# A change to a kernel

A Trainium2 kernel in raw Bass. Each change is traced through the code before it is run; then its result is given, and at the end why.

## The inputs

From the reference program:

~~~python
kernel_name = 'mk_gnn_preln_d4_gnn_r8_60ff62'
~~~

The reference program's inputs, by name, type and shape:

~~~text
x: float32 [6250, 160]
src: int32 [100000]
dst: int32 [100000]
edge_attr_10: float32 [100000, 10]
edge_attr_16: float32 [100000, 16]
edge_attr_3: float32 [100000, 3]
edge_attr_4: float32 [100000, 4]
edge_attr_64: float32 [100000, 64]
edge_attr_8: float32 [100000, 8]
node_vec1: float32 [6250, 1]
node_vec1_n2: float32 [6250, 1]
node_vec1_n3: float32 [6250, 1]
L0_gnn_Wfc1: float32 [16, 64]
L0_gnn_Wfc2: float32 [64, 192]
L0_gnn_Wsc0: float32 [64, 64]
L0_gnn_Wsc1: float32 [32, 32]
L0_gnn_Wl1_0: float32 [64, 64]
L0_gnn_Wl1_1: float32 [32, 32]
L0_gnn_Wl2_s: float32 [96, 64]
L0_gnn_Wl2_v: float32 [96, 32]
L0_gnn_Wa: float32 [96, 1]
L1_gnn_Ws_sc_a: float32 [64, 64]
L1_gnn_Wv_sc_a: float32 [32, 32]
L1_gnn_Ws_sc_c: float32 [64, 64]
L1_gnn_Wv_sc_c: float32 [32, 32]
L1_gnn_Ws_l1_a: float32 [64, 64]
L1_gnn_Wv_l1_a: float32 [32, 32]
L1_gnn_Ws_l1_c: float32 [64, 64]
L1_gnn_Wv_l1_c: float32 [32, 32]
L1_gnn_W_fc1: float32 [10, 100]
L1_gnn_W_fc2: float32 [100, 192]
L1_gnn_Ws_l2_a: float32 [96, 96]
L1_gnn_Wv_l2_a: float32 [96, 96]
L1_gnn_Ws_l2_c: float32 [96, 96]
L1_gnn_Wv_l2_c: float32 [96, 96]
L1_gnn_Ws_l3: float32 [96, 64]
L1_gnn_Wv_l3: float32 [96, 32]
L2_gnn_W_skip0: float32 [64, 96]
L2_gnn_W_skip1: float32 [32, 32]
L2_gnn_W_nl0: float32 [64, 64]
L2_gnn_W_nl1: float32 [32, 32]
L2_gnn_W_fc1: float32 [64, 64]
L2_gnn_W_fc2: float32 [64, 224]
L2_gnn_W_out_s: float32 [96, 96]
L2_gnn_W_out_v: float32 [128, 32]
L3_gnn_Wsc0: float32 [64, 64]
L3_gnn_Wsc1: float32 [32, 32]
L3_gnn_Wl1_0: float32 [64, 64]
L3_gnn_Wl1_1: float32 [32, 32]
L3_gnn_Wfc1: float32 [8, 64]
L3_gnn_Wfc2: float32 [64, 64]
L3_gnn_Wfc3: float32 [64, 192]
L3_gnn_Wl2_s: float32 [96, 64]
L3_gnn_Wl2_v: float32 [96, 32]
L3_gnn_Wa: float32 [96, 1]
~~~

## The kernel

This version passes the check below. Parts that the changes do not touch are left out, as marked.

~~~python
from contextlib import ExitStack
import concourse.bass as bass
from concourse import mybir
ALU = mybir.AluOpType
ACT = mybir.ActivationFunctionType
F32 = mybir.dt.float32
I32 = mybir.dt.int32
I16 = mybir.dt.int16
AX_X = mybir.AxisListType.X
N, E, D = 6250, 100000, 160
S, V = 64, 32
P = 128
# ... lines 13 to 18 left out
TILES = (E + (NT - 1) * (P - 1) + 2 * P - 1) // P
PAIRS = -(-((TILES + 1) // 2) // 8) * 8
QUADS = PAIRS // 2
ITERS = PAIRS // 8
MIXED = -(-(NT - 1) // 16)
WHOLE = ITERS - MIXED
ROWS_WHOLE, ROWS_MIXED = 32, 64
# ... lines 26 to 30 left out
HC = 4
RING = 4
# ... lines 33 to 42 left out
LAYERS = [
    dict(aw=385, xw=450, col=ROW_D["a16"], by_act=1, wn=192, rows=ROW_D, nout=161),
    dict(aw=384, xw=450, col=ROW_D["a10"], by_act=1, wn=192, rows=ROW_D, nout=320),
    dict(aw=480, xw=544, col=ROW_S["a64"], by_act=3, wn=224, rows=ROW_S, nout=192),
    dict(aw=384, xw=450, col=ROW_D["a8"], by_act=2, wn=192, rows=ROW_D, nout=161),
]
VM0, COUNT, CROSS = 96, 384, 384
PAIR_STEP = ROW_D["w"]
PAIR_ROWS = PAIR_STEP + ROW_D["sh"]
NC_IDENT, NC_TRI, NC_IOTA, NC_ONES, NC_BUCKET, NC_STEP = 0, 128, 256, 384, 512, 512 + NT
STEPC = -(-PAIRS // P)
# ... lines 54 to 67 left out
def gnn_kernel(nc, A, out):
    with ExitStack() as ctx:
        sem = lambda name: ctx.enter_context(nc.semaphore(name))
        rows_d = nc.dram_tensor("rows_by_dst", (SLOTS, ROW_D["w"]), F32).ap()
        rows_s = nc.dram_tensor("rows_by_src", (SLOTS, ROW_S["w"]), F32).ap()
        table = nc.dram_tensor("node_table", (NT * P, D), F32).ap()
# ... lines 74 to 76 left out
        arena = ctx.enter_context(nc.sbuf_tensor("arena", [P, TOTAL], F32))
        top = [0]
        def cut(*shape):
            n = 1
            for s in shape:
                n *= s
            off = top[0]
            top[0] += n
            assert top[0] <= TOTAL, (top[0], TOTAL)
            v = arena[:, off:off + n]
            if len(shape) == 2:
                v = v.rearrange("p (a b) -> p a b", b=shape[1])
            elif len(shape) == 3:
                v = v.rearrange("p (a b c) -> p a b c", b=shape[1], c=shape[2])
            elif len(shape) == 4:
                v = v.rearrange("p (a b c d) -> p a b c d", b=shape[1], c=shape[2], d=shape[3])
            return v
# ... lines 94 to 96 left out
        iota = const[:, NC_IOTA:NC_IOTA + P]
# ... lines 98 to 106 left out
        pair_rows = [cut((STEPC + 1) * P).bitcast(I16) for _ in range(2)]
# ... lines 108 to 143 left out
        for L, c in enumerate(LAYERS):
# ... lines 145 to 147 left out
            b["agg"] = cut(NT, c["aw"])
            b["w1"] = {0: lambda: cut(128), 1: lambda: cut(2, 100), 2: lambda: cut(64), 3: lambda: cut(128)}[L]()
            b["w2"] = cut(c["wn"] if L == 1 else 2 * c["wn"])
# ... lines 151 to 153 left out
            b["pv"] = cut(384 if L == 1 else 192)
            b["oa"] = cut(c["nout"])
            b["om"] = cut(3, c["nout"])
            if L == 2:
# ... lines 158 to 171 stand in the diff
            b["hT"] = [cut(4 if L == 1 else 2, P) for _ in range(2)]
            if L == 3:
                b["h1T"] = [cut(2, P) for _ in range(2)]
            top[0] = rings
            b["h"] = [cut(D) for _ in range(2)]
            b["hTs"] = [cut(P) for _ in range(2)]
            b["hTv"] = [cut(P) for _ in range(2)]
            b["u"] = [cut(352) for _ in range(2)]
            b["utmp"] = [cut(320) for _ in range(2)]
            b["sk"] = [cut(192) for _ in range(2)]
            b["scal"] = [cut(8) for _ in range(2)]
            top[0] = rings
            b["_pad"] = cut(2 * D + 4 * P + 2 * 352 + 2 * 320 + 2 * 192 + 16)
# ... lines 185 to 204 left out
        bank = ctx.enter_context(nc.psum_tensor("bank", [P, 8, 512], F32))
# ... lines 206 to 217 left out
        half_sum = sem("half_sum")
# ... lines 219 to 233 left out
        pool_steps = sem("pool_steps")
        rows_in = [sem(f"rows_in{i}") for i in range(4)]
        gath_in = [sem(f"gath_in{i}") for i in range(4)]
        prod_free = sem("prod_free")
        turned, turned_sb, hidden1, hidden1_sb, hidden2, hidden_sb = (
            sem(n) for n in ("turned", "turned_sb", "hidden1", "hidden1_sb", "hidden2", "hidden_sb"))
        e_scaled, dot_step = sem("e_scaled"), sem("dot_step")
        w_ready, first_products, copies_done, x_ready = sem("w_ready"), sem("first_products"), sem("copies_done"), sem("x_ready")
        sums_ready, summed = sem("sums_ready"), sem("summed")
# ... lines 243 to 338 left out
        tile_at = lambda t: bass.ds(X0 + t * D, D)
        x_tile = lambda t: arena[:, tile_at(t)]
        def agg_tile(L, t):
            return arena[:, bass.ds(B[L]["agg_off"] + t * LAYERS[L]["aw"], LAYERS[L]["aw"])]
        def out_count(upto, s):
            tiles = NT - NT // 2 if s == 0 else NT // 2
            return sum(16 * tiles * (2 if L == 2 else 1) for L in range(upto))
        def rows_base(L, q):
            return L * (MIXED * ROWS_MIXED + WHOLE * ROWS_WHOLE + (ROWS_WHOLE if q < 2 else 0))
        def whole_base(L, q):
            return rows_base(L, q) + MIXED * ROWS_MIXED
        def tile_of(L, j, g):
            return pair_rows[1 if L == 2 else 0][0:1, bass.ds(j + g * (STEPC * P), 1)]
# ... lines 352 to 358 stand in the diff
        mask_off = sq_off + NT
        ln_rstd_off = mask_off + 2 * NT + 3 * NT
        ln_bias_off = ln_rstd_off + NT
        def arena_col(off, t):
            return arena[:, off + t:off + t + 1] if isinstance(t, int) else arena[:, bass.ds(t + off, 1)]
        @block.sync
        def _(sp):
            sp.dma_start(const, A["consts"]).then_inc(const_in, 16)
            full = (NT - 1) * P
            def load_index(idx, name, landed):
                sp.dma_start(idx[:, 0:EM], A[name][0:REST].rearrange("(p c) -> p c", c=EM)).then_inc(landed, 16)
                with nc.allow_non_contiguous_dma(reason="the last columns, one index per partition"):
                    sp.dma_start(idx[:, EM:EM + 1], A[name][REST:REST + P].rearrange("(p o) -> p o", o=1)).then_inc(landed, 16)
                    sp.dma_start(idx[0:NLAST, EM + 1:EM + 2], A[name][REST + P:E].rearrange("(p o) -> p o", o=1)).then_inc(landed, 16)
# ... lines 373 to 400 left out
            def turn_buckets(o):
# ... lines 402 to 405 left out
                sp.dma_start(pair_rows[o][0:1, :], pairs_dram[o:o + 1, :]).then_inc(step_in, 16)
# ... lines 407 to 409 left out
            def load_payload(r, s):
# ... lines 411 to 413 left out
                col = r * (RING * HC) + HC * s
# ... lines 415 to 420 left out
                sp.dma_start(pay_s[s][:, :, 64:PAY_W], tail[:, bass.ds(col, HC), :]).then_inc(payload_in[s], 16)
# ... lines 422 to 428 left out
            for L, c in enumerate(LAYERS):
# ... lines 430 to 441 left out
                def store(t, s, k):
                    sp.wait_ge(u_ready, k + 2)
                    sp.dma_start(table[bass.ds(t * P, P), :], b["u"][s][:, 0:D]).then_inc(table_out[s], 16)
                    if L == 2:
                        sp.dma_start(skip_dram[bass.ds(t * P, P), :], b["u"][s][:, 160:352]).then_inc(table_out[s], 16)
# ... lines 447 to 475 left out
                def rows_free(k):
                    sp.wait_ge(x_ready, k)
                    sp.wait_ge(copies_done, k)
                def load_pair(s, v, tile):
                    sp.dma_start(b["rows"][s][:, 2 * v:2 * v + 2, :].rearrange("p u w -> p (u w)"),
                                 R[bass.ds(tile * P, 2 * P), :].rearrange("(p u) w -> p (u w)", u=2)).then_inc(rows_in[s], 16)
                def load_tile(s, u, tile):
# ... lines 483 to 489 stand in the diff
                                if mixed:
                                    load_tile(s, 2 * v + g, tile)
                                else:
# ... lines 493 to 497 left out
                load_iteration(0, first_round(L, "edges") if L == 0 else None, mixed=True)
                with sp.Fori(1, MIXED) as i:
                    load_iteration(i, payload(i), mixed=True)
                if moving:
                    with sp.Fori(MIXED, moving) as i:
                        load_iteration(i, payload(i))
# ... lines 504 to 510 stand in the diff
                    load_round(first_round(L, "post"))
                stage(sp, stage_of(L, 3))
                if L < 2:
                    load_rounds(first_round(L, "post") + 1, IN_POST[L])
                if L == 2:
                    def fetch(t, s, k):
                        if k is not None:
                            sp.wait_ge(o_y, k)
                        sp.dma_start(b["sk"][s], skip_dram[bass.ds(t * P, P), :]).then_inc(skip_in[s], 16)
                    fetch(0, 0, None)
                    fetch(1, 1, None)
                    with sp.Fori(0, NT // 2 - 1) as i:
# ... lines 523 to 535 left out
        def _(pool):
# ... lines 537 to 540 left out
            def scatter_rows(i, s):
                pool.wait_ge(payload_ready, i * 2 + (s + 1))
                pool.sem_inc(pool_steps, 1)
                for j in range(CC):
                    pool.indirect_dma_start(
                        out=rows_d, out_offset=bass.IndirectOffsetOnAxis(ap=adr[s][:, j:j + 1], axis=0),
                        in_=pay_d[s][:, j, :], in_offset=None).then_inc(scattered[s], 16)
            def scatter_rest():
                pool.wait_ge(rest_in, 16 * 8)
                pool.sem_inc(pool_steps, 1)
                pool.wait_ge(rest_ready, 1)
                pool.sem_inc(pool_steps, 1)
                for j, n in ((0, P), (1, NLAST)):
                    pool.indirect_dma_start(
                        out=rows_d, out_offset=bass.IndirectOffsetOnAxis(ap=addr_d[0:n, EM + j:EM + j + 1], axis=0),
                        in_=pay_rest[0:n, j, :], in_offset=None).then_inc(rest_scattered, 16)
            def send(s, j, r):
# ... lines 558 to 561 left out
                if j == 0:
                    pool.wait_ge(payload_in[s], r * 32 + (48 if last else 32))
                    pool.sem_inc(pool_steps, 1)
                w = ROW_S["w"]
                pool.indirect_dma_start(
                    out=rows_s, out_offset=bass.IndirectOffsetOnAxis(ap=pay_s[s].bitcast(I32)[0:n, j, w:w + 1], axis=0),
                    in_=pay_s[s][0:n, j, 0:w], in_offset=None).then_inc(sent[s], 16)
# ... lines 569 to 578 left out
            for L, c in enumerate(LAYERS):
# ... lines 580 to 585 left out
                if L == 0:
                    pool.wait_ge(prefilled_d, 16 * -(-(SLOTS // P) // 51))
                    pool.sem_inc(pool_steps, 1)
# ... lines 589 to 607 left out
                def gather(rs, q, s, k_rows, k_free):
                    pool.wait_ge(rows_in[q], k_rows)
                    pool.sem_inc(pool_steps, 1)
                    pool.wait_ge(prod_free, k_free)
                    pool.sem_inc(pool_steps, 1)
                    for g in range(2):
                        u = 2 * (rs % 2) + g
                        col = c["rows"]["idx"]
                        pool.indirect_dma_start(
# ... lines 617 to 625 stand in the diff
                moving = IN_EDGES[L] if L < 2 else 0
                whole_rows = lambda i: lambda q: i * ROWS_WHOLE + (whole_base(L, q) + ROWS_WHOLE * (1 - MIXED))
                with pool.Fori(0, MIXED) as i:
                    gather_iteration(i, i + first_round(L, "edges") if moving else None,
                                     lambda q: i * ROWS_MIXED + (rows_base(L, q) + ROWS_MIXED))
                if moving:
                    with pool.Fori(MIXED, moving) as i:
# ... lines 633 to 639 stand in the diff
                if L == 2:
                    def take(t, s, k):
                        pool.wait_ge(agg_T, k)
                        pool.tensor_copy(b["aggS"][s], agg_tile(L, t)).then_inc(agg_st, 1)
                    with pool.Fori(0, NT // 2) as i:
# ... lines 645 to 649 left out
        def _(act):
            act.wait_ge(const_in, 16)
            def load_chunk(k, s):
                for name, st in (("edge_attr_16", st16), ("edge_attr_10", st10), ("edge_attr_8", st8), ("edge_attr_4", st4)):
                    w = A[name].shape[1]
                    act.dma_start(st[s].rearrange("p c w -> p (c w)"),
                                  A[name][0:REST, :].rearrange("(p c) w -> p (c w)", c=EM)[:, bass.ds(k * (CC * w), CC * w)]).then_inc(stage_in[s], 16)
            def fill(i, s, more=True):
# ... lines 658 to 671 left out
                act.activation(pay_[:, :, r["sh"]:r["sh"] + 4], st4[s], ACT.Copy).then_inc(payload_ready, 1)
# ... lines 673 to 692 left out
            for L, c in enumerate(LAYERS):
# ... lines 694 to 706 left out
                act.activation(ln_rstd, ln_sq, ACT.Sqrt, bias=eps, scale=1.0 / D).then_inc(ln_b, 1)
# ... lines 708 to 711 left out
                def normed(t, s, k):
                    act.wait_ge(hT_ready, k)
                    act.activation(b["h"][s], x_tile(t), ACT.Relu, bias=arena_col(ln_bias_off, t),
                                   scale=arena_col(ln_rstd_off, t)).then_inc(h_ready, 1)
                def second(t, s, k):
                    act.wait_ge(f_ready, k)
                    act.activation(b["utmp"][s], bank[:, f_bank(L, s) + 1, 0:320], ACT.Copy, scale=arena_col(nv_off + NT, t)).then_inc(f_tmp, 1)
                NB = NT * L
                if L == 0:
# ... lines 721 to 723 left out
                    act.activation(pay_rest[:, :, r["dl"]:r["dl"] + 1], low_d[:, EM:EM + 2].rearrange("p (c o) -> p c o", o=1), ACT.Copy).then_inc(rest_ready, 1)
# ... lines 725 to 747 left out
                def act_turn(par, kt):
                    act.wait_ge(turned, kt)
                    rowsn, cols = (ROW_S["w"], 512) if L == 2 else (PAIR_ROWS, 256)
                    act.activation(b["tT"][par][0:rowsn, :, :], bank[0:rowsn, 0, 0:cols].rearrange("p (a b) -> p a b", b=P),
                                   ACT.Copy).then_inc(turned_sb, 1)
                def act_hidden(par, kh):
                    act.wait_ge(hidden1, kh)
                    if L == 0:
                        act.activation(b["hT"][par], bank[:, 1, 0:256].rearrange("p (a b) -> p a b", b=P), ACT.Silu, scale=0.25).then_inc(hidden_sb, 1)
                    elif L == 1:
                        act.activation(b["hT"][par][0:100, :, :], bank[0:100, 1, :].rearrange("p (a b) -> p a b", b=P), ACT.Silu).then_inc(hidden_sb, 1)
                    elif L == 2:
                        act.activation(b["hT"][par], bank[:, 1, 0:256].rearrange("p (a b) -> p a b", b=P), ACT.Relu).then_inc(hidden_sb, 1)
                    else:
                        act.activation(b["h1T"][par], bank[:, 1, 0:256].rearrange("p (a b) -> p a b", b=P), ACT.Gelu_apprx_tanh,
                                       scale=8.0 ** -0.5).then_inc(hidden1_sb, 1)
                def act_hidden2(par, kh):
                    act.wait_ge(hidden2, kh)
                    act.activation(b["hT"][par], bank[:, 1, 256:512].rearrange("p (a b) -> p a b", b=P), ACT.Gelu_apprx_tanh,
# ... lines 767 to 782 stand in the diff
                    act.wait_ge(first_products, kp)
                    s, q = n % 2, (n // 2) % 4
                    for g in range(2):
                        for m in range(3 - by_act, 3):
                            sh = c["rows"]["sh"] + m + (0 if L == 2 else 1)
                            v = VM0 + 96 * m
# ... lines 789 to 813 stand in the diff
                    act.activation(b["aggS"][s], agg_tile(L, t), ACT.Copy, scale=arena_col(recip_off, t) if L == 0 else 1.0).then_inc(agg_st, 1)
                def after(t, s, k):
                    if L == 1:
                        act.wait_ge(o_ready, k)
                        act.activation(b["utmp"][s][:, 0:160], bank[:, 4 + s, 160:320], ACT.Copy, scale=arena_col(mask_off + NT, t)).then_inc(o_tmp, 1)
# ... lines 819 to 842 left out
        def _(pe):
            pe.sem_inc(hT_ready, 2)
            pe.sem_inc(agg_T, 2)
# ... lines 846 to 855 left out
            for L, c in enumerate(LAYERS):
# ... lines 857 to 894 left out
                with pe.Fori(0, NT // 2) as i:
                    for s in range(2):
                        turn_h(1 - s, i * 2 + (NB + s + 2))
                        mix(s, i * 2 + (NB + s + 1), i * 2 + (NB + s + 1))
                        if L in SPIN_PRE:
                            spin(2, 1, SPIN_PRE[L])
# ... lines 901 to 907 stand in the diff
                        pe.wait_ge(turned_sb, k_bank)
                    rows = b["rows"][q]
                    if L == 2:
                        for u in range(4):
                            ins = pe.transpose(bank[0:ROW_S["w"], 0, P * u:P * u + P], rows[:, u, :], ident)
                    else:
                        flat = rows.rearrange("p a b -> p (a b)")
                        for v in range(2):
                            ins = pe.transpose(bank[0:PAIR_ROWS, 0, P * v:P * v + P],
                                               flat[:, 2 * PAIR_STEP * v:2 * PAIR_STEP * v + PAIR_ROWS], ident)
                    ins.then_inc(turned, 1)
                def first_layer(par, k_turned, k_bank):
                    pe.wait_ge(turned_sb, k_turned)
                    if k_bank is not None:
                        pe.wait_ge(hidden_sb, k_bank)
                    tT = b["tT"][par]
                    if L == 2:
                        for g in range(2):
                            ins = pe.matmul(bank[64 * g:64 * g + 64, 1, 0:256], b["w1"][0:ROW_S["w"], :],
                                            tT[0:ROW_S["w"], g:4:2, :], start=True, stop=True, tile_position=(0, 64 * g))
                    elif L == 1:
                        for u in range(4):
                            ins = pe.matmul(bank[0:100, 1, P * u:P * u + P], b["w1"][0:PAIR_ROWS, u % 2, :],
                                            tT[0:PAIR_ROWS, u // 2, :], start=True, stop=True)
                    else:
                        ins = pe.matmul(bank[:, 1, 0:256], b["w1"][0:PAIR_ROWS, :], tT[0:PAIR_ROWS, :, :], start=True, stop=True)
                    ins.then_inc(hidden1, 1)
                def second_layer(par, k):
                    pe.wait_ge(hidden1_sb, k)
                    for v in range(2):
                        ins = pe.matmul(bank[:, 1, 256 + P * v:256 + P * v + P], b["wmid"], b["h1T"][par][:, v, :], start=True, stop=True)
                    ins.then_inc(hidden2, 1)
                def edge_weights(rp, par, s, k_hidden, k_free):
                    pe.wait_ge(hidden_sb, k_hidden)
                    pe.wait_ge(prod_free, k_free)
                    if L == 1:
                        for g in range(2):
                            ins = pe.matmul(bank[:, 2 + s, wn * g:wn * g + wn], b["hT"][par][0:100, 2 * rp + g, :], b["w2"][0:100, :],
                                            start=True, stop=True)
# ... lines 947 to 962 stand in the diff
                first_layer(0, QB + 1, QB if L else None)
# ... lines 964 to 984 stand in the diff
                spin(0, 5)
                stage(pe, stage_of(L, 3))
                def turn_sums(s, k):
                    pe.wait_ge(agg_st, k)
                    a = b["aggS"][s]
                    if L == 2:
                        pe.transpose(bank[0:96, 2 * s, 0:P], a[:, CROSS:CROSS + 96], ident)
# ... lines 992 to 1023 left out
        def _(dve):
# ... lines 1025 to 1028 left out
            dve.sem_inc(x_ready, 8)
            dve.sem_inc(copies_done, 8)
            dve.sem_inc(prod_free, 4)
            dve.sem_inc(summed, 2)
            dve.sem_inc(u_ready, 2)
            dve.sem_inc(node_x, 2)
# ... lines 1035 to 1043 left out
                ins = dve.tensor_scalar(blank[:, :, r["idx"]:r["idx"] + 1].bitcast(I32), iota[:, 0:n].rearrange("p (c o) -> p c o", o=1),
                                        row, 29.0, ALU.add, ALU.mult)
# ... lines 1046 to 1095 left out
            for o, (idx, addr, low, landed) in enumerate(((idx_d, addr_d, low_d, idx_in), (idx_s, addr_s, low_s, idx_s_in))):
# ... lines 1097 to 1101 left out
                if o == 0:
                    dve.drain().then_inc(bucket_ready, 1)
                    dve.sem_inc(low_ready, 1)
                n0 = step.n
                def count(k, buf):
                    dve.tensor_scalar(buf[:, 0:EC], bucket[:, 0:EC], bval(k), 0.0, ALU.is_equal, ALU.add,
                                      accum_out=totals[:, bass.ds(k, 1)]).then_inc(dve_step, 1)
# ... lines 1109 to 1135 left out
                dve.sem_inc(done, 1)
                def chunk_slots(k, s):
# ... lines 1138 to 1143 left out
                    dve.tensor_tensor(hot[:, :, 1:CC + 1], bucket[:, cols].unsqueeze(1).to_broadcast([P, NT, CC]),
                                      bucket_p.unsqueeze(2).to_broadcast([P, NT, CC]), ALU.is_equal).then_inc(done, 1)
# ... lines 1146 to 1151 left out
                    with nc.allow_low_precision(reason="one whole number and zeros: exact"):
                        dve.tensor_reduce(ad, own.rearrange("p k c -> p c k"), AX_X, ALU.add).then_inc(done, 1)
# ... lines 1154 to 1165 left out
            dve.tensor_reduce(vec_norm[:, 0, :], vec_sq, AX_X, ALU.add).then_inc(vec_summed, 1)
# ... lines 1167 to 1178 left out
            half = (NT + 1) // 2
# ... lines 1180 to 1187 left out
            for L, c in enumerate(LAYERS):
                b = B[L]
                xw, wn = c["xw"], c["wn"]
# ... lines 1191 to 1251 left out
                if L:
                    dve.wait_ge(ln_b, 2 * L)
                    dve.tensor_reduce(ln_sq, sq3d, AX_X, ALU.add).then_inc(ln_a, 1)
# ... lines 1255 to 1266 left out
                def finish(t, s, k, kout, ks):
# ... lines 1268 to 1282 left out
                    if L in (1, 2):
                        dve.tensor_copy(agg_tile(L, t), tri[:, 0:1].to_broadcast([P, c["aw"]]))
# ... lines 1285 to 1288 left out
                    finish(t, t % 2, NB + t + 1, out_count(L, t % 2) if L else None, t + 1)
                with dve.Fori(0, NT // 2 - 1) as i:
                    for s in range(2):
                        evacuate(1 - s, i * 2 + (NB + s + 4))
# ... lines 1293 to 1334 stand in the diff
                        n = 3 - c["by_act"]
# ... lines 1336 to 1359 stand in the diff
                            add(r % 2, load(0), k_sums, k_prev)
                        else:
                            tiles = load(0), load(1)
                            dve.wait_ge(summed, k_prev)
                            add_both(r % 2, tiles, k_sums, half + (r + 1))
# ... lines 1365 to 1371 stand in the diff
                    iteration(i)
                stage(dve, stage_of(L, 3))
                if L == 0:
                    counts = b["agg"][:, :, COUNT]
# ... lines 1376 to 1383 left out
                def result(t, s, k, ks, kk, k_skip):
# ... lines 1385 to 1398 left out
                    if L == 2:
# ... lines 1400 to 1404 left out
                        dve.tensor_tensor(u[:, 256:352].rearrange("p (v m) -> p v m", m=3), u[:, 96:192].rearrange("p (v m) -> p v m", m=3),
                                          gt[:, 64:96].unsqueeze(2).to_broadcast([P, 32, 3]), ALU.mult).then_inc(dve_step, 1)
# ... lines 1407 to 1433 left out
~~~

## The check

Each version is built for the chip and then run in the instruction-level simulator with its race detector on. The run must end, and the outputs must be finite and agree with the reference within bounds. A version can fail by a data race, a semaphore race, a deadlock, NaN or inf, wrong values, a read of memory that it has not written, or a refusal by the build. The simulator fills memory that was never written with NaN and refuses most reads of bytes that still belong to an earlier tile.

## Change 1, to the kernel above

~~~diff
--- before.py
+++ after.py
@@ -158,14 +158,14 @@
                 b["oc"] = cut(c["nout"])
             rings = top[0]
             b["rows"] = [cut(4, c["rows"]["w"]) for _ in range(4)]
-            b["gath"] = [cut(2, D) for _ in range(4)]
-            b["X"] = [cut(2, c["xw"]) for _ in range(2)]
-            b["S"] = [cut(2, P) for _ in range(2)]
-            b["esh"] = [cut(2, 3, V) for _ in range(2)]
-            b["dot"] = [cut(2, V) for _ in range(2)]
+            at_once = 4 if L == 2 else 2
+            b["gath"] = [cut(at_once, D) for _ in range(4)]
+            b["X"] = [cut(at_once, c["xw"]) for _ in range(2)]
+            b["S"] = [cut(at_once, P) for _ in range(2)]
+            b["esh"] = [cut(at_once, 3, V) for _ in range(2)]
+            b["dot"] = [cut(at_once, V) for _ in range(2)]
             if L == 2:
-                b["cA"], b["cB"] = ([cut(2, 3, V) for _ in range(4)] for _ in range(2))
-                b["cC"] = [cut(2, 3, V) for _ in range(2)]
+                b["cA"], b["cB"], b["cC"] = ([cut(4, 3, V) for _ in range(2)] for _ in range(3))
             else:
                 b["E0"] = [cut(2, D) for _ in range(4)]
             b["tT"] = [cut(4 if L == 2 else 2, P) for _ in range(2)]
@@ -352,7 +352,14 @@
         def bucket_of(L, j, g):
             return pair_rows[1 if L == 2 else 0][0:1, bass.ds(j + (STEPC + 1 + g * STEPC) * P, 1)]
         def gath_base(L, s):
-            return L * (2 * ITERS + (1 if s == 0 else 0))
+            return sum(64 * ITERS + (0 if s else 64 if l == 2 else 32) for l in range(L))
+        def unit_base(L):
+            return sum((QUADS if l == 2 else PAIRS) + 1 for l in range(L))
+        def sum_bank(L, s, g=0):
+            if L == 2:
+                return bank[:, 6 + (g or s), 0:LAYERS[L]["aw"]]
+            return bank[:, 4 + 2 * s + g, 0:LAYERS[L]["aw"]]
+        quad_weights = lambda s: bank[:, 2 + 2 * s:4 + 2 * s, :].rearrange("p g (v w) -> p v g w", v=2)
         nv_off = X0 + NT * D
         recip_off = nv_off + 3 * NT
         sq_off = recip_off + NT
@@ -483,7 +490,7 @@
                     sp.dma_start(b["rows"][s][:, u, :], R[bass.ds(tile * P, P), :]).then_inc(rows_in[s], 16)
                 def load_iteration(i, r, mixed=False):
                     for s in range(4):
-                        rows_free(i * 8 + ((PAIRS + 1) * L + 2 * s + 2))
+                        rows_free(i * 4 + (unit_base(L) + s + 5) if L == 2 else i * 8 + (unit_base(L) + 2 * s + 2))
                         for v in range(2):
                             for g in range(2 if mixed else 1):
                                 tile = sp.value_load(tile_of(L, i * 8 + (2 * s + v), g), min_val=0, max_val=2 * PAIRS - 1 if mixed else 2 * PAIRS - 2)
@@ -504,7 +511,7 @@
                 with sp.Fori(max(MIXED, moving), ITERS) as i:
                     load_iteration(i, None)
                 for s in range(2):
-                    rows_free((PAIRS + 1) * L + 2 * (QUADS + s) + 2)
+                    rows_free(unit_base(L) + QUADS + s + 5 if L == 2 else unit_base(L) + 2 * (QUADS + s) + 2)
                     for v in range(2):
                         load_pair(s, v, 2 * PAIRS + 4 * s + 2 * v)
                 if L < 2:
@@ -617,9 +624,24 @@
                             out=b["gath"][s][:, g, :], out_offset=None, in_=table,
                             in_offset=bass.IndirectOffsetOnAxis(ap=b["rows"][q].bitcast(I32)[:, u, col:col + 1], axis=0),
                         ).then_inc(gath_in[s], 16)
+                def gather_quad(q, k_rows, k_free):
+                    pool.wait_ge(rows_in[q], k_rows)
+                    pool.sem_inc(pool_steps, 1)
+                    pool.wait_ge(prod_free, k_free)
+                    pool.sem_inc(pool_steps, 1)
+                    col = c["rows"]["idx"]
+                    for u in range(4):
+                        pool.indirect_dma_start(
+                            out=b["gath"][q][:, u, :], out_offset=None, in_=table,
+                            in_offset=bass.IndirectOffsetOnAxis(ap=b["rows"][q].bitcast(I32)[:, u, col:col + 1], axis=0),
+                        ).then_inc(gath_in[q], 16)
                 def gather_iteration(i, r, rows_of):
+                    if L == 2:
+                        for q in range(4):
+                            gather_quad(q, rows_of(q), i * 4 + (unit_base(L) + q + 1))
+                        return
                     for k in range(8):
-                        gather(k, k // 2, k % 4, rows_of(k // 2), i * 8 + ((PAIRS + 1) * L + k + 1))
+                        gather(k, k // 2, k % 4, rows_of(k // 2), i * 8 + (unit_base(L) + k + 1))
                         if r is not None:
                             for j in range(HC // 2):
                                 send(k // 2, HC // 2 * (k % 2) + j, r)
@@ -633,7 +655,11 @@
                         gather_iteration(i, i + first_round(L, "edges"), whole_rows(i))
                 with pool.Fori(max(MIXED, moving), ITERS) as i:
                     gather_iteration(i, None, whole_rows(i))
-                gather(0, 0, 0, whole_base(L, 0) + ROWS_WHOLE * (WHOLE + 1), (PAIRS + 1) * L + PAIRS + 1)
+                last_rows = whole_base(L, 0) + ROWS_WHOLE * (WHOLE + 1)
+                if L == 2:
+                    gather_quad(0, last_rows, unit_base(L) + QUADS + 1)
+                else:
+                    gather(0, 0, 0, last_rows, unit_base(L) + PAIRS + 1)
                 stage(pool, stage_of(L, 3))
                 if L < 2:
                     send_rounds(first_round(L, "post"), IN_POST[L])
@@ -767,16 +793,21 @@
                                    scale=0.125).then_inc(hidden_sb, 1)
                 def act_scale(n, i):
                     gs, q = n % 4, (n // 2) % 4
-                    act.wait_ge(gath_in[gs], i * 64 + 32 * (gath_base(L, gs) + 1 + n // 4))
+                    act.wait_ge(gath_in[gs], i * 64 + (gath_base(L, gs) + 32 * (1 + n // 4)))
                     sh = c["rows"]["sh"]
                     for g in range(2):
-                        G = b["gath"][gs][:, g, :]
-                        col = lambda m: b["rows"][q][:, 2 * (n % 2) + g, sh + m:sh + m + 1]
-                        if L == 2:
-                            act.activation(b["cA"][gs][:, g, 2, :], G[:, 64:96], ACT.Copy, scale=col(1))
-                            ins = act.activation(b["cB"][gs][:, g, 0, :], G[:, 128:160], ACT.Copy, scale=col(1))
-                        else:
-                            ins = act.activation(b["E0"][gs][:, g, :], G, ACT.Copy, scale=col(0))
+                        ins = act.activation(b["E0"][gs][:, g, :], b["gath"][gs][:, g, :], ACT.Copy,
+                                             scale=b["rows"][q][:, 2 * (n % 2) + g, sh:sh + 1])
+                    ins.then_inc(e_scaled, 1)
+                def act_scale_quad(q, i, k_free):
+                    s, gs = q % 2, q % 4
+                    act.wait_ge(gath_in[gs], i * 64 + (gath_base(L, gs) + 64 * (1 + q // 4)))
+                    act.wait_ge(prod_free, k_free)
+                    sh = c["rows"]["sh"]
+                    for u in range(4):
+                        G, col = b["gath"][gs][:, u, :], b["rows"][gs][:, u, sh + 1:sh + 2]
+                        act.activation(b["cA"][s][:, u, 2, :], G[:, 64:96], ACT.Copy, scale=col)
+                        ins = act.activation(b["cB"][s][:, u, 0, :], G[:, 128:160], ACT.Copy, scale=col)
                     ins.then_inc(e_scaled, 1)
                 by_act = c["by_act"]
                 def act_last(n, kp):
@@ -789,25 +820,43 @@
                             ins = act.activation(b["X"][s][:, g, v:v + 64], b["X"][s][:, g, c["xw"] - 64:c["xw"]], ACT.Copy,
                                                  scale=b["rows"][q][:, 2 * (n % 2) + g, sh:sh + 1])
                     ins.then_inc(copies_done, 1)
-                QB, PB = (QUADS + 2) * L, (PAIRS + 1) * L
+                def act_last_quad(q, k):
+                    act.wait_ge(first_products, k)
+                    X = b["X"][q % 2]
+                    for u in range(4):
+                        for m in range(3):
+                            sh, v = c["rows"]["sh"] + m, VM0 + 96 * m
+                            ins = act.activation(X[:, u, v:v + 64], X[:, u, c["xw"] - 64:c["xw"]], ACT.Copy, scale=b["rows"][q][:, u, sh:sh + 1])
+                    ins.then_inc(copies_done, 1)
+                QB, PB = (QUADS + 2) * L, unit_base(L)
                 act_turn(0, QB + 1)
                 act_turn(1, QB + 2)
                 act_hidden(0, QB + 1)
                 if L == 3:
                     act_hidden2(0, 1)
                 act_hidden(1, QB + 2)
-                act_scale(0, 0)
-                with act.Fori(0, ITERS) as i:
-                    for q in range(4):
-                        act_last(2 * q, i * 8 + (PB + 2 * q + 1))
-                        act_scale(2 * q + 1, i)
-                        act_turn(q % 2, i * 4 + (QB + q + 3))
-                        if L == 3:
-                            act_hidden2((q + 1) % 2, i * 4 + (q + 2))
-                        act_last(2 * q + 1, i * 8 + (PB + 2 * q + 2))
-                        act_scale(2 * q + 2, i)
-                        act_hidden(q % 2, i * 4 + (QB + q + 3))
-                act_last(0, PB + PAIRS + 1)
+                if L == 2:
+                    act_scale_quad(0, 0, PB + 3)
+                    with act.Fori(0, ITERS) as i:
+                        for q in range(4):
+                            act_last_quad(q, i * 4 + (PB + q + 1))
+                            act_turn(q % 2, i * 4 + (QB + q + 3))
+                            act_scale_quad(q + 1, i, i * 4 + (PB + q + 4))
+                            act_hidden(q % 2, i * 4 + (QB + q + 3))
+                    act_last_quad(0, PB + QUADS + 1)
+                else:
+                    act_scale(0, 0)
+                    with act.Fori(0, ITERS) as i:
+                        for q in range(4):
+                            act_last(2 * q, i * 8 + (PB + 2 * q + 1))
+                            act_scale(2 * q + 1, i)
+                            act_turn(q % 2, i * 4 + (QB + q + 3))
+                            if L == 3:
+                                act_hidden2((q + 1) % 2, i * 4 + (q + 2))
+                            act_last(2 * q + 1, i * 8 + (PB + 2 * q + 2))
+                            act_scale(2 * q + 2, i)
+                            act_hidden(q % 2, i * 4 + (QB + q + 3))
+                    act_last(0, PB + PAIRS + 1)
                 stage(act, stage_of(L, 3))
                 def take(t, s, k):
                     act.wait_ge(agg_T, k)
@@ -901,7 +950,7 @@
                 mix(0, NB + NT, NB + NT)
                 stage(pe, stage_of(L, 2))
                 wn = c["wn"]
-                QB, PB = (QUADS + 2) * L, (PAIRS + 1) * L
+                QB, PB = (QUADS + 2) * L, unit_base(L)
                 def turn(q, par, k_rows, k_bank):
                     pe.wait_ge(rows_in[q], k_rows)
                     if k_bank is not None:
@@ -947,16 +996,23 @@
                     else:
                         ins = pe.matmul(bank[:, 2 + s, 0:2 * wn], b["hT"][par][:, rp, :], b["w2"], start=True, stop=True)
                     ins.then_inc(w_ready, 1)
-                def sums(s, k_x, k_free, mixed):
+                def quad_edge_weights(par, k_hidden, k_free):
+                    pe.wait_ge(hidden_sb, k_hidden)
+                    pe.wait_ge(prod_free, k_free)
+                    for v in range(2):
+                        for g in range(2):
+                            half = slice(64 * g, 64 * g + 64)
+                            ins = pe.matmul(quad_weights(par)[:, v, g, 0:wn], b["hT"][par][half, v, :], b["w2"][half, wn * g:wn * g + wn],
+                                            start=True, stop=True, tile_position=(64 * g, 0))
+                    ins.then_inc(w_ready, 1)
+                def sums(s, j, k_x, k_free, mixed):
                     pe.wait_ge(x_ready, k_x + 8)
                     pe.wait_ge(copies_done, k_x + 8)
                     pe.wait_ge(summed, k_free)
-                    X, Sx = b["X"][s], b["S"][s]
                     for g in range(2):
-                        if mixed:
-                            ins = pe.matmul(bank[:, 4 + 2 * s + g, 0:c["aw"]], Sx[:, g, :], X[:, g, 0:c["aw"]], start=True, stop=True)
-                        else:
-                            ins = pe.matmul(bank[:, 4 + 2 * s, 0:c["aw"]], Sx[:, g, :], X[:, g, 0:c["aw"]], start=g == 0, stop=g == 1)
+                        u = 2 * j + g if L == 2 else g
+                        to = sum_bank(L, s if L != 2 else 0 if mixed else j, g if mixed else 0)
+                        ins = pe.matmul(to, b["S"][s][:, u, :], b["X"][s][:, u, 0:c["aw"]], start=mixed or g == 0, stop=mixed or g == 1)
                     ins.then_inc(sums_ready, 1)
                 turn(0, 0, rows_base(L, 0) + ROWS_MIXED, QB if L else None)
                 turn(1, 1, rows_base(L, 1) + ROWS_MIXED, QB + 1)
@@ -964,21 +1020,34 @@
                 if L == 3:
                     second_layer(0, 1)
                 first_layer(1, QB + 2, QB + 1)
-                edge_weights(0, 0, 0, QB + 1, PB + 3)
+                if L == 2:
+                    quad_edge_weights(0, QB + 1, PB + 3)
+                else:
+                    edge_weights(0, 0, 0, QB + 1, PB + 3)
                 def edge_iteration(i, rows_of, mixed=False):
                     for q in range(4):
                         nq = (q + 2) % 4
+                        if L == 2:
+                            quad_edge_weights((q + 1) % 2, i * 4 + (QB + q + 2), i * 4 + (PB + q + 4))
+                            turn(nq, q % 2, rows_of(nq, 0 if q < 2 else 1), i * 4 + (QB + q + 2))
+                            k = i * 8 + (PAIRS * L + 2 * q + (2 if mixed else 1))
+                            sums(q % 2, 0, i * 4 + (PB + q + 1), k, mixed)
+                            first_layer(q % 2, i * 4 + (QB + q + 3), i * 4 + (QB + q + 2))
+                            sums(q % 2, 1, i * 4 + (PB + q + 1), k + 1, mixed)
+                            continue
                         turn(nq, q % 2, rows_of(nq, 0 if q < 2 else 1), i * 4 + (QB + q + 2))
                         if L == 3:
                             second_layer((q + 1) % 2, i * 4 + (q + 2))
                         edge_weights(1, q % 2, 1, i * 4 + (QB + q + 1), i * 8 + (PB + 2 * q + 4))
-                        sums(0, i * 8 + (PB + 2 * q + 1), i * 8 + (PAIRS * L + 2 * q + 1), mixed)
+                        sums(0, 0, i * 8 + (PB + 2 * q + 1), i * 8 + (PAIRS * L + 2 * q + 1), mixed)
                         first_layer(q % 2, i * 4 + (QB + q + 3), i * 4 + (QB + q + 2))
                         edge_weights(0, (q + 1) % 2, 0, i * 4 + (QB + q + 2), i * 8 + (PB + 2 * q + 5))
-                        sums(1, i * 8 + (PB + 2 * q + 2), i * 8 + (PAIRS * L + 2 * q + 2), mixed)
+                        sums(1, 0, i * 8 + (PB + 2 * q + 2), i * 8 + (PAIRS * L + 2 * q + 2), mixed)
                 with pe.Fori(0, MIXED - 1) as i:
                     edge_iteration(i, lambda q, later: i * ROWS_MIXED + (rows_base(L, q) + ROWS_MIXED * (1 + later)), mixed=True)
                 edge_iteration(MIXED - 1, lambda q, later: whole_base(L, q) + ROWS_WHOLE * later, mixed=True)
+                if L == 2:
+                    pe.wait_ge(summed, PAIRS * L + 8 * MIXED + 2)
                 with pe.Fori(MIXED, ITERS) as i:
                     edge_iteration(i, lambda q, later: i * ROWS_WHOLE + (whole_base(L, q) + ROWS_WHOLE * (1 + later - MIXED)))
                 pe.wait_ge(turned_sb, QB + QUADS + 2)
@@ -1293,42 +1362,31 @@
                         finish(i * 2 + (s + 2), s, i * 2 + (NB + s + 3), i * per + (out_count(L, s) + per), i * 2 + (s + 3))
                 finish(NT - 1, 0, NB + NT, out_count(L, 0) + per * (NT // 2), NT)
                 stage(dve, stage_of(L, 2))
-                QB, PB = (QUADS + 2) * L, (PAIRS + 1) * L
+                QB, PB = (QUADS + 2) * L, unit_base(L)
                 rw = c["rows"]
                 def products(rp, q, gs, s, k_gath, k):
                     dve.wait_ge(gath_in[gs], k_gath)
                     X, G, esh, dot = b["X"][s], b["gath"][gs], b["esh"][s], b["dot"][s]
-                    E0 = G if L == 2 else b["E0"][gs]
+                    E0 = b["E0"][gs]
                     W = bank[:, 2 + s, 0:2 * wn].rearrange("p (g w) -> p g w", w=wn)
                     rows, onehot = b["rows"][q][:, 2 * rp:2 * rp + 2, :], b["S"][s]
-                    sh1 = rw["sh"] + (0 if L == 2 else 1)
+                    sh1 = rw["sh"] + 1
                     sh = lambda m, n, w: rows[:, :, sh1 + m:sh1 + m + n].unsqueeze(3).to_broadcast([P, 2, n, w])
                     by_m = lambda a: a.rearrange("p g (m v) -> p g m v", m=3)
                     w_m = lambda o: W[:, :, o:o + V].unsqueeze(2).to_broadcast([P, 2, 3, V])
                     e1 = by_m(G[:, :, 64:160])
-                    ins = dve.tensor_tensor(esh, e1, sh(0, 3, V), ALU.mult)
-                    if L == 2:
-                        cA, cB = b["cA"][gs], b["cB"][gs]
-                        dve.tensor_tensor(cA[:, :, 0:2, :], e1[:, :, 1:3, :], sh(2, 2, V), ALU.mult)
-                        ins = dve.tensor_tensor(cB[:, :, 1:3, :], e1[:, :, 0:2, :], sh(2, 2, V), ALU.mult)
-                    ins.then_inc(dot_step, 1)
+                    dve.tensor_tensor(esh, e1, sh(0, 3, V), ALU.mult).then_inc(dot_step, 1)
                     dve.wait_ge(w_ready, k)
                     w1e0 = X[:, :, xw - 64:xw]
                     dve.tensor_tensor(w1e0, W[:, :, 64:128], G[:, :, 0:64], ALU.mult).then_inc(first_products, 1)
                     dve.wait_ge(dot_step, k * 2 - 1)
-                    ins = dve.tensor_reduce(dot, esh.rearrange("p g m v -> p g v m"), AX_X, ALU.add)
+                    dve.tensor_reduce(dot, esh.rearrange("p g m v -> p g v m"), AX_X, ALU.add).then_inc(dot_step, 1)
                     dve.wait_ge(e_scaled, k)
-                    if L == 2:
-                        ins = dve.tensor_tensor(b["cC"][s], cA, cB, ALU.subtract)
-                    ins.then_inc(dot_step, 1)
                     Xv = by_m(X[:, :, VM0:VM0 + 288])
                     dve.tensor_tensor(X[:, :, 0:64], W[:, :, 0:64], E0[:, :, 0:64], ALU.mult)
                     dve.tensor_tensor(Xv[:, :, :, 64:96], w_m(128), by_m(E0[:, :, 64:160]), ALU.mult)
                     dve.wait_ge(dot_step, k * 2)
-                    ins = dve.tensor_tensor(X[:, :, 64:96], W[:, :, 160:192], dot, ALU.mult)
-                    if L == 2:
-                        ins = dve.tensor_tensor(by_m(X[:, :, CROSS:CROSS + 96]), w_m(192), b["cC"][s], ALU.mult)
-                    ins.then_inc(prod_free, 1)
+                    dve.tensor_tensor(X[:, :, 64:96], W[:, :, 160:192], dot, ALU.mult).then_inc(prod_free, 1)
                     ins = dve.tensor_tensor(onehot, iota.unsqueeze(1).to_broadcast([P, 2, P]),
                                             rows[:, :, rw["dl"]:rw["dl"] + 1].to_broadcast([P, 2, P]), ALU.is_equal)
                     if c["by_act"] < 3:
@@ -1336,24 +1394,58 @@
                         dve.wait_ge(first_products, k)
                         ins = dve.tensor_tensor(Xv[:, :, 0:n, 0:64], w1e0.unsqueeze(2).to_broadcast([P, 2, n, 64]), sh(0, n, 64), ALU.mult)
                     ins.then_inc(x_ready, 1)
+                def quad_products(gs, k_gath, k):
+                    dve.wait_ge(gath_in[gs], k_gath)
+                    s = gs % 2
+                    X, G, esh, dot = b["X"][s], b["gath"][gs], b["esh"][s], b["dot"][s]
+                    cA, cB, cC, W, rows = b["cA"][s], b["cB"][s], b["cC"][s], quad_weights(s), b["rows"][gs]
+                    sh = lambda m, n, w: rows[:, :, rw["sh"] + m:rw["sh"] + m + n].unsqueeze(3).to_broadcast([P, 4, n, w])
+                    by_m = lambda a: a.rearrange("p g (m v) -> p g m v", m=3)
+                    split = lambda a: a.rearrange("p (v g) w -> p v g w", g=2)
+                    w_m = lambda v, o: W[:, v, :, o:o + V].unsqueeze(2).to_broadcast([P, 2, 3, V])
+                    e1 = by_m(G[:, :, 64:160])
+                    dve.tensor_tensor(esh, e1, sh(0, 3, V), ALU.mult)
+                    dve.tensor_tensor(cA[:, :, 0:2, :], e1[:, :, 1:3, :], sh(2, 2, V), ALU.mult)
+                    dve.tensor_tensor(cB[:, :, 1:3, :], e1[:, :, 0:2, :], sh(2, 2, V), ALU.mult).then_inc(dot_step, 1)
+                    dve.wait_ge(w_ready, k)
+                    dve.tensor_tensor(split(X[:, :, xw - 64:xw]), W[:, :, :, 64:128], split(G[:, :, 0:64]), ALU.mult).then_inc(first_products, 1)
+                    dve.wait_ge(dot_step, k * 2 - 1)
+                    dve.tensor_reduce(dot, esh.rearrange("p g m v -> p g v m"), AX_X, ALU.add)
+                    dve.wait_ge(e_scaled, k)
+                    dve.tensor_tensor(cC, cA, cB, ALU.subtract).then_inc(dot_step, 1)
+                    Xv = by_m(X[:, :, VM0:VM0 + 288])
+                    dve.tensor_tensor(split(X[:, :, 0:64]), W[:, :, :, 0:64], split(G[:, :, 0:64]), ALU.mult)
+                    for v in range(2):
+                        two = slice(2 * v, 2 * v + 2)
+                        dve.tensor_tensor(Xv[:, two, :, 64:96], w_m(v, 128), e1[:, two, :, :], ALU.mult)
+                    dve.wait_ge(dot_step, k * 2)
+                    dve.tensor_tensor(split(X[:, :, 64:96]), W[:, :, :, 160:192], split(dot), ALU.mult)
+                    for v in range(2):
+                        two = slice(2 * v, 2 * v + 2)
+                        ins = dve.tensor_tensor(by_m(X[:, two, CROSS:CROSS + 96]), w_m(v, 192), cC[:, two, :, :], ALU.mult)
+                    ins.then_inc(prod_free, 1)
+                    dve.tensor_tensor(b["S"][s], iota.unsqueeze(1).to_broadcast([P, 4, P]),
+                                      rows[:, :, rw["dl"]:rw["dl"] + 1].to_broadcast([P, 4, P]), ALU.is_equal).then_inc(x_ready, 1)
                 def add(s, tile, k_sums, k_prev):
                     dve.wait_ge(sums_ready, k_sums)
                     dve.wait_ge(summed, k_prev)
                     a = agg_tile(L, tile)
-                    sm = bank[:, 4 + 2 * s, 0:c["aw"]]
-                    dve.tensor_tensor(a, a, sm, ALU.add).then_inc(summed, 1)
+                    dve.tensor_tensor(a, a, sum_bank(L, s), ALU.add).then_inc(summed, 1)
                 def add_both(s, tiles, k_sums, k_half):
                     dve.wait_ge(sums_ready, k_sums)
                     a = agg_tile(L, tiles[0])
-                    dve.tensor_tensor(a, a, bank[:, 4 + 2 * s, 0:c["aw"]], ALU.add).then_inc(half_sum, 1)
+                    dve.tensor_tensor(a, a, sum_bank(L, 0 if L == 2 else s, 0), ALU.add).then_inc(half_sum, 1)
                     dve.wait_ge(half_sum, k_half)
                     a = agg_tile(L, tiles[1])
-                    dve.tensor_tensor(a, a, bank[:, 5 + 2 * s, 0:c["aw"]], ALU.add).then_inc(summed, 1)
+                    dve.tensor_tensor(a, a, sum_bank(L, 0 if L == 2 else s, 1), ALU.add).then_inc(summed, 1)
                 def iteration(i, half=None):
                     for r in range(8):
-                        n = r + 1
-                        products(n % 2, (n // 2) % 4, n % 4, n % 2,
-                                 i * 64 + 32 * (gath_base(L, n % 4) + 1 + n // 4), i * 8 + (PB + n + 1))
+                        n = r // 2 + 1 if L == 2 else r + 1
+                        if L != 2:
+                            products(n % 2, (n // 2) % 4, n % 4, n % 2,
+                                     i * 64 + (gath_base(L, n % 4) + 32 * (1 + n // 4)), i * 8 + (PB + n + 1))
+                        elif r % 2 == 0:
+                            quad_products(n % 4, i * 64 + (gath_base(L, n % 4) + 64 * (1 + n // 4)), i * 4 + (PB + n + 1))
                         load = lambda g: dve.value_load(bucket_of(L, i * 8 + r, g), min_val=0, max_val=NT - 1)
                         k_sums, k_prev = i * 8 + (PAIRS * L + r + 1), i * 8 + (PAIRS * L + r + 2)
                         if half is None:
@@ -1365,7 +1457,10 @@
                 if L == 0:
                     for s in range(2):
                         dve.memset(b["X"][s][:, :, COUNT:COUNT + 1], 1.0)
-                products(0, 0, 0, 0, 32 * (gath_base(L, 0) + 1), PB + 1)
+                if L == 2:
+                    quad_products(0, gath_base(L, 0) + 64, PB + 1)
+                else:
+                    products(0, 0, 0, 0, gath_base(L, 0) + 32, PB + 1)
                 with dve.Fori(0, MIXED) as i:
                     iteration(i, i * 8 + 8 * MIXED * L)
                 with dve.Fori(MIXED, ITERS) as i:
~~~

### Trace

1. Hunks in order.
 - Buffers: for L=2, `gath`, `X`, `S`, `esh`, `dot` hold 4 tiles; `cA`, `cB`, `cC` become 2 slots of 4.
 - Helpers: new `gath_base`, `unit_base`, `sum_bank`, `quad_weights` (banks 2-5).
 - SP: `rows_free` thresholds.
 - Pool: `gather_quad`, four gathers per quad, last gather.
 - ACT: `act_scale_quad`, `act_last_quad`, a separate L=2 loop.
 - PE: `quad_edge_weights` (row tiles), `sums` with `j`, reordered loop, an added `summed` wait.
 - DVE: `products` without L=2, new `quad_products`, sums read through `sum_bank`.

2. Constants. N=6250 gives NT=49, TILES=830, PAIRS=416, QUADS=208, ITERS=52, MIXED=3. `unit_base(2)`=2·417=834; `unit_base(3)`=834+209=1043. Per-unit semaphores in L=2 must advance 209. `e_scaled`: one call before the loop plus 4·52, so 209. `copies_done`: 208 plus the last, 209. `w_ready`, `first_products`, `prod_free`, `x_ready`: each 1+208. `dot_step`: two per quad (cB, then cC), matching `k * 2`. So L=3 starts with the bases it uses.

3. Gather counts. For l≠2 a slot receives two pairs of 32 per iteration, 64·52, and slot 0 one extra 32. For l=2 it receives one quad of 64 per iteration and slot 0 an extra 64. `gath_base` says exactly that. First quad waits base+64; n=4 in trip i waits `i*64`+base+128, the second fill of slot 0. Last, i=51, n=4: base+64·53, which the final `gather_quad(0, ...)` supplies. Full counts are awaited, as the Trainium skill's DMA page requires.

4. Can a gather overwrite a live `gath` slot? `prod_free` starts at 4; quad n waits PB+n+1, so n-4 has finished. In `quad_products` the increment sits on the last cross product, after every G read and after `wait_ge(e_scaled, k)`, which also covers ACT's reads. No overwrite.

5. Row slots. Quad n waits PB+n+5 on `x_ready` and `copies_done`, both starting at 8: 8+PB+(n-4)+1. Initial loads 0..3 ask at most PB+8, available. The tail loads 208 and 209 ask PB+213 and PB+214, meaning quads 204 and 205 finished, reachable. PE's transpose of the old rows is earlier in the chain through `w_ready`. Consistent.

6. PSUM weights. Slot 0 is banks 2,3; slot 1 is 4,5; 2·256 columns per bank, wn=224 fits. The PSUM page warns that different row tiles may not write one bank at once. Here g chooses both row tile (0 or 64) and the bank, since the rearrangement keeps g as the bank index; v only chooses columns 0 or 256 in that bank. The two v matmuls of one g use the same row tile. Both have `start=True` and nothing accumulates, so the second clearing bits loses no data.

7. Index agreement. `first_layer` puts tiles `g:4:2` at partitions 64g, so half g, column v is u=2v+g. `quad_weights[:, v, g]` and `split` with `(v g)` give the same u. The old matmul used all 128 rows over `2*wn` columns to separate the two halves; the new one takes `b["w2"][half, wn*g:...]`, the corresponding diagonal block. The fill of `w2` is left out, but the old expression only works if that block holds the weights.

8. Reuse of weights banks. Quad n waits `prod_free` ≥ PB+n+3, so n-2 is finished. All W reads precede that increment on DVE, whose queue is strict FIFO. DVE may read slot 0 while PE writes slot 1: different banks.

9. Does X get overwritten before `sums` reads it? DVE's X writes for n follow `w_ready` n. PE issues `quad_edge_weights` for q+1 after both `sums` of q-1, and the TensorE page says matmuls complete in program order. The wait on `copies_done` before those sums covers ACT's reads too. ACT's next copies follow `first_products`. Closed. `S` for n is written after the same wait.

10. `cA`/`cB` have only two slots now. ACT writes column blocks 2 and 0 early; `act_scale_quad` waits PB+n+3 on `prod_free`, so the subtract of n-2 is over. DVE's parts are its own, and `dot_step` ≥ 2k-1 stands before the subtract. `cC` is read after `dot_step` ≥ 2k.

11. Sums banks 6,7. Mixed pairs use both: j=0 waits `PAIRS*L`+2q+2, j=1 one more. With `summed` starting at 2, pair p waits for p-1. DVE's `add_both` reads `sum_bank(L,0,0)` and `(L,0,1)`: 6 and 7. Whole pairs use 6+j and wait p+1, thus p-2; DVE reads 6+r%2. At the switch, pair 25 alone would ask for pair 23 done, while pair 24 might ask only for pair 22 and meet pair 23's bank 6 read. The added `wait_ge(summed, PAIRS*L + 8*MIXED + 2)` demands all 24. Closed.

12. Deadlock? First trip: PE emits weights for quad 1 (`prod_free` PB+4, initially met), transposes quad 2, then `sums(0,0)`. ACT does last(0), turn(2), scale(1). DVE does products(1), add 0, add 1. PE's `sums(0,1)` needs only pair 0 added, and add 0 needs only `sums(0,0)`. `first_layer` between them needs ACT's turn of quad 2, which ACT runs before scale(1). Next q=1: weights for quad 2 need hidden QB+3, after scale(1), and quad 0 finished. Later trips repeat it. At i=51, q=3, products(208) needs weights 208 and gather 208, both issued; transpose 209 has its tail row load. No cycle.

13. Operands. W spans two PSUM banks as the only PSUM input; every DVE view has at most four dimensions including partitions; fp32 throughout. X columns 0:64, 64:96, 96:384 and 384:480 all get written for four tiles before sums; 480:544 is only the intermediate.

14. Space. L=2 grows by 1280+2176+512+384+128+384=4864 words, 19456 bytes. `TOTAL` and many cuts are left out, so the total cannot be formed; this is the one open risk, ending in a build refusal.

15. Forecast: the riskiest new access is the mixed-to-whole reuse of banks 6 and 7, closed by the added `summed` wait; the row-tiled weights are closed by g selecting the bank. No fault follows from the printed lines, so a pass is expected.

Verdict before the run: it passes the check (chance of passing: 84 in 100).

### Result

The version passed the check. It also gave the right result on a Trainium2 chip.

## Why change 1 passed

A near version failed with a data race:

~~~text
RaceCondition: Single-core race (core 0)
WRITE(arena) without proper synchronization with prior op READ(arena) which is DVE instruction #4881, but this WRITE is only synchronized with DVE instructions through #4880. The current op is SDMA packets on HWDGE queue of SP (qSPDynamicHW) engines 0,1,2,3,4,5,6,7,8,9,10,11,12,13,14,15 (#875 on engine 0).
Prior Instruction I-13378 : DVE TensorTensor wait:S[gath_in0]>=137 out=[dt.float32@arena_set+35660:[[51900, 128], [1, 192]]] in=[dt.float32@arena_set+32132:[[51900, 128], [160, 2], [1, 96]], dt.float32@arena_set+31463:[[51900, 128], [40, 2], [1, 3], [0, 32]]] op=AluOpType.mult  update:S[dot_step]++1
[cut]
~~~

From that version to this one:

~~~diff
--- before.py
+++ after.py
@@ -361,14 +361,4 @@
             return bank[:, 4 + 2 * s + g, 0:LAYERS[L]["aw"]]
         quad_weights = lambda s: bank[:, 2 + 2 * s:4 + 2 * s, :].rearrange("p g (v w) -> p v g w", v=2)
-        def rows_base(L, q):
-            return L * (MIXED * ROWS_MIXED + WHOLE * ROWS_WHOLE + (ROWS_WHOLE if q < 2 else 0))
-        def whole_base(L, q):
-            return rows_base(L, q) + MIXED * ROWS_MIXED
-        def tile_of(L, j, g):
-            return pair_rows[1 if L == 2 else 0][0:1, bass.ds(j + g * (STEPC * P), 1)]
-        def bucket_of(L, j, g):
-            return pair_rows[1 if L == 2 else 0][0:1, bass.ds(j + (STEPC + 1 + g * STEPC) * P, 1)]
-        def gath_base(L, s):
-            return L * (2 * ITERS + (1 if s == 0 else 0))
         nv_off = X0 + NT * D
         recip_off = nv_off + 3 * NT
~~~

The easiest break is the count base for `gath_in`. DVE's `products` reads `rows` and `gath` without waiting on `rows_in`; for its first product in a layer, into `esh`, only `dve.wait_ge(gath_in[gs], k_gath)` puts it after the row load, through the gather that itself waited on `rows_in`. The code decides: the base must be the increments of all earlier layers. The new `gath_base` gives 64·52+32 = 3360 for slot 0 of layer 1, and the first call waits 3392.

In the near version the old definitions stand after the new ones, so the last `gath_base` wins: `L * (2 * ITERS + (1 if s == 0 else 0))`, 105 at L=1. The callers no longer multiply by 32, so the wait is 105+32 = 137, as the message prints. Layer 0 already left 3360, so the wait is met at once.

I-13378 is the layer 1 product into `esh`; its strides 160 and 40 fit `gath` and `rows`. The DMA's buffer is not named, but it is likely the load of `rows[0]`. That load is ordered only through DVE #4880, while #4881 reads the slot unordered. Layer 0 is unaffected, its base being 0. The earlier kernel protected this with `32 * (gath_base(L, 0) + 1)`. The chip result covers the passing version; the near version on a chip is not run.

The trace in hindsight. Step 3 decided it: it recounted 64 per trip plus the extra 32 or 64 against `gath_base`, which is the line the near version loses. Step 11 closes the switch from mixed to whole tiles: 8·3 pairs plus the initial 2. Step 7 rested on the left-out fill of `w2`, and step 14 on the left-out `TOTAL`; the pass settles both, since the kernel was built and its values agreed, also on a chip.

To carry over. When a helper changes units, here from pairs gathered, which the callers multiplied by 32, to semaphore increments, check that its callers use the same unit and that no later definition of the same name replaces it. Compute the first wait of the second layer, since layer 0 has base zero and hides the error.
